# A change to a kernel

A Trainium2 kernel in raw Bass. Each change is traced through the code before it is run; then its result is given, and at the end why.

## The inputs

From the reference program:

~~~python
kernel_name = 'mk_gnn_resnorm_d2_gnn_r16_f9fbe6'
~~~

The reference program's inputs, by name, type and shape:

~~~text
x: float32 [6250, 256]
src: int32 [100000]
dst: int32 [100000]
edge_attr_194: float32 [100000, 194]
edge_weight: float32 [100000]
L0_gnn_W1: float32 [256, 256]
L0_gnn_b1: float32 [256]
L0_gnn_W2: float32 [256, 256]
L0_gnn_b2: float32 [256]
L1_gnn_Wq1: float32 [256, 256]
L1_gnn_bq1: float32 [256]
L1_gnn_Wk1: float32 [256, 256]
L1_gnn_bk1: float32 [256]
L1_gnn_Wv1: float32 [256, 256]
L1_gnn_bv1: float32 [256]
L1_gnn_We1: float32 [194, 256]
L1_gnn_Ws1: float32 [256, 256]
L1_gnn_bs1: float32 [256]
L1_gnn_Wq2: float32 [256, 256]
L1_gnn_bq2: float32 [256]
L1_gnn_Wk2: float32 [256, 256]
L1_gnn_bk2: float32 [256]
L1_gnn_Wv2: float32 [256, 256]
L1_gnn_bv2: float32 [256]
L1_gnn_We2: float32 [194, 256]
L1_gnn_Ws2: float32 [256, 256]
L1_gnn_bs2: float32 [256]
~~~

## The kernel

This version passes the check below. Parts that the changes do not touch are left out, as marked.

~~~python
from contextlib import ExitStack
import numpy as np
import concourse.bass as bass
from concourse import mybir
P = 128
D = 256
H = 4
C = D // H
KD = D // P
HV = C + 1
VALS = H * HV
BATCH = 16
# ... lines 13 to 19 left out
NODE_AHEAD = 5
# ... lines 21 to 23 left out
I32 = mybir.dt.int32
ALU = mybir.AluOpType
ACT = mybir.ActivationFunctionType
AXIS = mybir.AxisListType
class Shapes:
    def __init__(self, nodes, edges, attrs):
        self.nodes, self.edges, self.attrs = nodes, edges, attrs
        self.blocks = -(-nodes // P)
        self.rows = self.blocks * P
# ... lines 33 to 38 left out
        self.ka = -(-attrs // 32) * 16
        assert nodes <= NOWHERE and self.blocks + 1 <= P
class Phase:
    def __init__(self, nc, name):
        self.nc, self.name, self.stack = nc, name, ExitStack()
        self.signals = []
# ... lines 45 to 47 left out
    def sb(self, name, shape, dtype=F32):
        return self.stack.enter_context(self.nc.sbuf_tensor(f"{self.name}_{name}", shape, dtype))
    def psum(self, name):
        return self.stack.enter_context(self.nc.psum_tensor(f"{self.name}_{name}", [P, 512], F32))
    def sem(self, name):
        self.signals.append(self.nc.alloc_semaphore(name=f"{self.name}_{name}"))
        return self.signals[-1]
    def sems(self, name, n):
        return [self.sem(f"{name}{i}") for i in range(n)]
# ... lines 57 to 61 left out
def rows_of(table, index):
    return dict(in_=table, in_offset=bass.IndirectOffsetOnAxis(ap=index, axis=0))
class Numbers:
    def __init__(self, e, name, row, most):
        self.e, self.row, self.most = e, row, most
        self.regs = [e.alloc_register(name=f"{name}{n}") for n in range(4)]
    def at(self, i):
# ... lines 69 to 74 stand in the diff
    k = {}
    def sb(name, shape, dtype=F32):
        k[name] = keep.enter_context(nc.sbuf_tensor(name, shape, dtype))
        return k[name]
    ident = sb("ident", [P, P])
    iota = sb("iota", [P, P])
# ... lines 81 to 93 stand in the diff
        firsts = ph.sb("firsts", [B1, s.tiles])
        below = ph.sb("below", [B1, s.tiles])
# ... lines 96 to 106 left out
        count = ph.sb("count", [P, B])
        upto = ph.sb("upto", [P, B])
        shift = ph.sb("shift", [P, B])
# ... lines 110 to 116 stand in the diff
        tile_of = ph.sb("tile_of", [P, G], I32)
        dst_i = ph.sb("dst_i", [P, G, P], I32)
        src_i = ph.sb("src_i", [P, G, P], I32)
        w = ph.sb("w", [P, G, P])
# ... lines 121 to 130 stand in the diff
        single = ph.sb("single", [1, 2, S])
# ... lines 132 to 138 stand in the diff
            ph.sem(n) for n in ("tiles_found", "starts_made", "starts_spread", "reckoned"))
        floated, located, penned, turn_done, src_taken, others_taken = (
# ... lines 141 to 153 stand in the diff
                e.wait_ge(quad_down, 1)
                e.dma_start(quad_table, quad_rows[:]).then_inc(quad_stored, 16)
# ... lines 156 to 194 left out
            def _(e):
                e.wait_ge(ident_made, 2)
                e.wait_ge(starts_made, 4)
# ... lines 198 to 213 stand in the diff
                e.tensor_copy(firsts[:], firsts_i[:]).then_inc(tiles_found, 1)
# ... lines 215 to 269 left out
                e.tensor_scalar(tile_of[:], moved[:], float(s.tiles - 1), None, ALU.min).then_inc(reckoned, 1)
                e.tensor_scalar(quad[:, 3, :], moved[:], float(s.tiles - 1), None, ALU.min).then_inc(quad_set, 1)
# ... lines 272 to 279 stand in the diff
                    e.tensor_copy(src_f[:, g, :], src_i[:, g, :]).then_inc(floated, 1)
# ... lines 281 to 286 stand in the diff
                    e.wait_ge(penned, 2 * g + 1)
# ... lines 288 to 296 stand in the diff
                e.tensor_tensor(link[:, 1:S], quads[:, 0, 1:], quads[:, 1, 0:S - 1], ALU.is_equal).then_inc(linked, 1)
                e.wait_ge(linked, 3)
                e.tensor_tensor(link[:, 1:S], link[:, 1:S], same[:, 1:], ALU.mult).then_inc(linked, 1)
# ... lines 300 to 318 left out
class BlockProduct:
    def __init__(self, ph, s, cols, w, biases, table, psum):
        self.s, self.cols_table, self.table, self.psum = s, cols, table, psum
        self.w_table, self.biases = w, biases
        self.cols = ph.sb("block_cols", [P, 2, KD, P])
        self.w = ph.sb("block_w", [P, KD, D])
        self.bias = ph.sb("block_bias", [P, len(biases), D])
        self.rows = ph.sb("block_rows", [P, 2, D])
        self.cols_got, self.stored = ph.sems("block_cols_got", 2), ph.sems("block_stored", 2)
        self.w_got, self.bias_made, self.product_done, self.added = (
            ph.sem(n) for n in ("block_w_got", "block_bias_made", "block_product", "block_added"))
        self.due = {i: b for i in range(s.steps) for b in range(i * s.blocks // s.steps, (i + 1) * s.blocks // s.steps)}
    def load_weights(self, e):
        e.dma_start(self.w[:], self.w_table).then_inc(self.w_got, 16)
        for n, bias in enumerate(self.biases):
            e.dma_start(self.bias[:, n, :], bias.to_broadcast([P, D])).then_inc(self.w_got, 16)
        self.load(e, 0)
    def load(self, e, b):
        if b < self.s.blocks:
            if b >= 2:
                e.wait_ge(self.product_done, b - 1)
            e.dma_start(self.cols[:, b % 2, :, :], self.cols_table[:, :, b * P:(b + 1) * P]).then_inc(self.cols_got[b % 2], 16)
# ... lines 341 to 367 left out
def edge_pass_weighted(nc, k, t, s, own_table):
    T, AHEAD, R, SUMS = s.steps, 8, 6, 4
    with Phase(nc, "e0") as ph:
        x = ph.sb("x", [P, AHEAD, D])
        mask = ph.sb("mask", [P, R, P])
        own = BlockProduct(ph, s, t["x_cols"], t["w1"], [t["b1"], t["b2"]], own_table, ph.psum("own")[:, 0:D])
        sums = [ph.psum(f"sum{u}") for u in range(SUMS)]
        x_got = ph.sems("x_got", AHEAD)
        masked, summed, added = ph.sem("masked"), ph.sem("summed"), ph.sem("added")
        acc = k["acc"]
# ... lines 378 to 412 left out
                        e.tensor_scalar(mask[:, i % R, :], k["iota"][:], k["local"][:, i:i + 1], k["weight"][:, i:i + 1],
                                        ALU.is_equal, ALU.mult).then_inc(masked, 1)
# ... lines 415 to 423 left out
class NodeTools:
    def __init__(self, ph, n):
        self.n = n
        self.stats = ph.sb("stats", [P, n, 6])
        self.mv = ph.sb("mv", [P, n, 2])
        self.rs = ph.sb("rs", [P, n])
        self.eps = ph.sb("eps", [P, 1])
        self.eps_set, self.stats_done, self.spread_done, self.root_done, self.inverted, self.normal = (
            ph.sem(n) for n in ("eps_set", "stats_done", "spread_done", "root_done", "inverted", "normal"))
# ... lines 433 to 455 left out
class Turn:
    def __init__(self, ph, k, name):
        self.k = k
        self.psum = ph.psum(f"{name}_turn")
        self.cols = ph.sb(f"{name}_cols", [P, 2, KD, P])
        self.turned, self.copied = ph.sem(f"{name}_turned"), ph.sem(f"{name}_copied")
    def turn(self, e, b, x):
# ... lines 463 to 466 left out
    def copy(self, e, b):
        e.wait_ge(self.turned, b + 1)
        e.activation(self.cols[:, b % 2, :, :].rearrange("p a n -> p (a n)"), self.psum[:, 0:KD * P],
# ... lines 470 to 484 stand in the diff
        e.dma_start(self.bias[:], self.b_table[:, 0:3 * D].to_broadcast([P, 3 * D])).then_inc(self.w_got, 16)
    def store_cols(self, e, b):
        e.wait_ge(self.turn.copied, b + 1)
# ... lines 488 to 504 left out
    def add_bias(self, e, b, half):
# ... lines 506 to 509 left out
        if half == 0:
            if b >= 2:
                e.wait_ge(self.rows_stored[b % 2], 16 * (b // 2))
            e.tensor_tensor(self.rows[:, b % 2, :], self.psum[0][:], self.bias[:, lo:hi], ALU.add).then_inc(self.added[0], 1)
        else:
# ... lines 515 to 527 stand in the diff
        tools = NodeTools(ph, 2)
        w2 = ph.sb("w2", [P, KD, D])
        x = ph.sb("x", [P, NODE_AHEAD, D])
        own = ph.sb("own", [P, NODE_AHEAD, D])
# ... lines 532 to 534 left out
        x1 = ph.sb("x1", [P, 3, D])
# ... lines 536 to 542 stand in the diff
                                "floored", "flipped", "scaled", "zeroed"))
        def in_range(b):
            return 0 <= b < B
        with nc.Block() as block:
            @block.sync
            def _(e):
                def load(b):
                    u = b % NODE_AHEAD
                    if b >= NODE_AHEAD:
                        e.wait_ge(scaled, b - NODE_AHEAD + 1)
                    e.dma_start(x[:, u, :], t["x_rows"][b * P:(b + 1) * P, :]).then_inc(x_got[u], 16)
                    e.dma_start(own[:, u, :], own_table[b * P:(b + 1) * P, :]).then_inc(x_got[u], 16)
# ... lines 555 to 662 left out
class ConvRows:
    def __init__(self, ph, k, s, skip_table, n):
        self.k, self.s, self.n, self.skip_table = k, s, n, skip_table
        self.skip = ph.sb("skip", [P, NODE_AHEAD, D])
        self.rec = ph.sb("rec", [P, n, H])
        self.rows = ph.sb("rows", [P, n, D])
        self.skip_got = ph.sems("skip_got", NODE_AHEAD)
        self.bounded, self.flipped, self.divided, self.added = (
            ph.sem(n) for n in ("bounded", "flipped", "divided", "added"))
    def sums(self, b):
        return self.k["acc"][:, b * VALS:(b + 1) * VALS].rearrange("p (h c) -> p h c", h=H)
    def load(self, e, b):
        u = b % NODE_AHEAD
        if b >= NODE_AHEAD:
            e.wait_ge(self.added, b - NODE_AHEAD + 1)
        e.dma_start(self.skip[:, u, :], self.skip_table[b * P:(b + 1) * P, :]).then_inc(self.skip_got[u], 16)
# ... lines 679 to 686 left out
    def divide(self, e, b):
        u = b % self.n
        e.wait_ge(self.flipped, b + 1)
        e.tensor_tensor(self.rows[:, u, :].rearrange("p (h c) -> p h c", h=H), self.sums(b)[:, :, 0:C],
                        self.rec[:, u, :].unsqueeze(2).to_broadcast([P, H, C]), ALU.mult).then_inc(self.divided, 1)
    def add(self, e, b):
        u, v = b % self.n, b % NODE_AHEAD
# ... lines 694 to 705 stand in the diff
            @block.sync
            def _(e):
                project.load_weights(e)
# ... lines 709 to 755 left out
def node_pass_last(nc, k, t, s, skip_table, x1_table, out):
    B, N = s.blocks, 4
    with Phase(nc, "n2") as ph:
        tools = NodeTools(ph, N)
        conv = ConvRows(ph, k, s, skip_table, N)
        x1 = ph.sb("x1", [P, NODE_AHEAD, D])
        y = ph.sb("y", [P, N, D])
        x1_got, out_stored, summed = ph.sems("x1_got", NODE_AHEAD), ph.sems("out_stored", N), ph.sem("summed")
        rows = conv.rows
        pairs = [[b for b in (first, first + 1) if b < B] for first in range(0, B, 2)]
        with nc.Block() as block:
            @block.sync
            def _(e):
                def load(b):
                    u = b % NODE_AHEAD
                    conv.load(e, b)
                    if b >= NODE_AHEAD:
                        e.wait_ge(summed, b - NODE_AHEAD + 1)
                    e.dma_start(x1[:, u, :], x1_table[b * P:(b + 1) * P, :]).then_inc(x1_got[u], 16)
# ... lines 775 to 823 left out
            @block.scalar
# ... lines 825 to 835 stand in the diff
        we = ph.sb("we", [s.ka, 2, D])
        ea = ph.sb("ea", [s.ka, NE, 2 * P])
# ... lines 838 to 857 stand in the diff
        mx = ph.sb("mx", [P, P])
# ... lines 859 to 864 left out
        old = ph.sb("old", [1, H])
        scale = ph.sb("scale", [1, 2, H])
# ... lines 867 to 882 stand in the diff
        def skips_added(e, i):
# ... lines 884 to 889 stand in the diff
        with nc.Block() as block:
            @block.sync
            def _(e):
                tile = Numbers(e, f"{name}_tile", k["tile_row"], s.tiles - 1)
                def load_attrs(i):
                    n = tile.at(i)
                    if i >= NE:
                        e.wait_ge(e_done, i - NE + 1)
                    e.dma_start(ea[:, i % NE, :], t["attr_tiles"][bass.ds(n, 1), :, :].rearrange("o k c -> (o k) c")
# ... lines 899 to 905 stand in the diff
                    if j == 0:
                        e.wait_ge(cleared, 8)
# ... lines 908 to 922 left out
                for i in range(T):
# ... lines 924 to 929 left out
                    if i in skip.due:
                        skip.load(e, skip.due[i] + 1)
                        skip.store(e, skip.due[i])
# ... lines 933 to 966 stand in the diff
                    c, at = i // QUAD % 2, i % QUAD * P
                    e.matmul(pe_q[i % 2][:, 0:D], pick[:, c, at:at + P], rows, start=True, stop=True).then_inc(q_done, 1)
                def softmax(j, step, i):
                    if step == 0:
                        e.wait_ge(dots_done, (j + 1) * BATCH)
# ... lines 972 to 986 left out
                    elif step == 6:
                        e.wait_ge(mx_done, j + 1)
                        e.transpose(small[0:1, 0:RW], mx[:, 0:1], ident[:])
                        e.transpose(small[0:1, RW:2 * RW], mx[:, P - 1:P], ident[:]).then_inc(edge_rows, 1)
                    elif step == 7:
                        e.wait_ge(exp_done, j + 1)
# ... lines 993 to 1015 stand in the diff
                        if i >= BATCH + last:
                            e.wait_ge(ex_done, min((i - last) // BATCH, batches))
                        if i >= BATCH + before:
                            e.wait_ge(ends_down, min((i - before) // BATCH, batches))
                        skip.multiply(e, skip.due[i])
                    j, step = step_at(i)
                    if j is not None:
                        softmax(j, step, i)
                    if 0 <= i - LAG - 1 < T:
# ... lines 1025 to 1031 stand in the diff
                    e.memset(row[:], -BIG).then_inc(cleared, 1)
# ... lines 1033 to 1060 stand in the diff
                def backward(j, initial):
                    return e.tensor_tensor_scan(mx[:, ::-1], pen[:, j % 2, 1:P + 1][:, ::-1], fw[:, ::-1], initial,
                                                ALU.add, ALU.max)
                def softmax(j, step):
# ... lines 1065 to 1099 left out
                    elif step == 7:
# ... lines 1101 to 1109 left out
                        e.tensor_scalar(scale[:, j % 2, :], scale[:, j % 2, :], k["goes_on"][:, j:j + 1], None,
                                        ALU.mult).then_inc(drop_done, 1)
# ... lines 1112 to 1152 stand in the diff
                            e.wait_ge(back_done, j - 1)
                        e.activation(lr[:, j % 2, :], flat, ACT.Copy, scale=1.0 / float(np.sqrt(C))).then_inc(lr_done, 1)
                    elif step == 6:
                        e.wait_ge(less_max, j + 1)
                        e.activation(lr[:, j % 2, :], lr[:, j % 2, :], ACT.Exp).then_inc(exp_done, 1)
                    elif step == 7:
                        e.wait_ge(back_done, j + 1)
                        if j >= 2:
                            e.wait_ge(weighed, (j - 1) * BATCH)
                        e.activation(ex[:, j % 2, :, :].rearrange("p h r -> p (h r)"), back[:, 0:P],
# ... lines 1163 to 1190 stand in the diff
    singles = scratch("singles", [2, s.table])
    skip_of = [(cols[c], t[f"w_proj{c + 1}"][:, :, 3 * D:], t[f"b_proj{c + 1}"][:, 3 * D:], skip[c]) for c in (0, 1)]
# ... lines 1193 to 1202 stand in the diff
    s = Shapes(n, e, f)
# ... lines 1204 to 1244 left out
~~~

## The check

Each version is built for the chip and then run in the instruction-level simulator with its race detector on. The run must end, and the outputs must be finite and agree with the reference within bounds. A version can fail by a data race, a semaphore race, a deadlock, NaN or inf, wrong values, a read of memory that it has not written, or a refusal by the build. The simulator fills memory that was never written with NaN and refuses most reads of bytes that still belong to an earlier tile. The race detector takes semaphore waits and drains, with what follows from them, as order. Queue order serves between TensorE's matmuls and transposes, except in the row-tile case below; on another engine it does not order a compute instruction's write after an earlier compute instruction's read, whatever the distance. It also counts as data races, when nothing orders them, two engines on one PSUM bank and 32-partition quadrant, reads included; two matmuls from different row tiles of one tiling mode into one bank and quadrant; and two Pool instructions in which different Q7 cores both read or both write the same 16 partitions, the cores being counted from each operand's start partition. A wait on an engine's compute instruction covers its earlier compute instructions. Most reads of SBUF or PSUM bytes last written under another tensor's name are refused, padding included.

## Change 1, to the kernel above

~~~diff
--- before.py
+++ after.py
@@ -69,6 +69,9 @@
         if i % 4 == 0:
             self.e.load(self.regs, self.row[:, i:i + 4])
         return self.e.snap(self.regs[i % 4], min_val=0, max_val=self.most)
+    def only(self, i):
+        self.e.load(self.regs[0], self.row[:, i:i + 1])
+        return self.e.snap(self.regs[0], min_val=0, max_val=self.most)
 def tables(nc, keep, t, s, pens, locals16, singles):
     G, B, S = s.groups, s.blocks, s.table
     B1 = B + 1
@@ -81,13 +84,14 @@
     own = sb("own", [P, 1])
     src = sb("src", [P, S], I32)
     local = sb("local", [P, S])
-    weight = sb("weight", [P, S])
-    numbers = keep.enter_context(nc.sbuf_tensor("numbers", [65, S], I32))
-    tile_row, acc_row, q_row = (numbers[at:at + 1, :] for at in (0, 32, 64))
-    k.update(tile_row=tile_row, acc_row=acc_row, q_row=q_row)
+    target = sb("target", [P, S], I32)
+    numbers = keep.enter_context(nc.sbuf_tensor("numbers", [97, S], I32))
+    tile_row, acc_row, q_row, bank_row = (numbers[at:at + 1, :] for at in (0, 32, 64, 96))
+    k.update(tile_row=tile_row, acc_row=acc_row, q_row=q_row, bank_row=bank_row)
     goes_on = sb("goes_on", [1, s.batches])
     acc = sb("acc", [P, B * VALS])
-    sb("q", [P, B * D])
+    q = sb("q", [P, B * D])
+    weight = k["weight"] = q[:, 0:S]
     one = sb("one", [P, 1])
     with Phase(nc, "setup") as ph:
         firsts_i = ph.sb("firsts_i", [B1, s.tiles], I32)
@@ -110,7 +114,10 @@
         delta = ph.sb("delta", [P, B])
         past = ph.sb("past", [P, G, B])
         past_by = ph.sb("past_by", [P, G, B])
-        quad = ph.sb("quad", [P, 4, G])
+        quad = ph.sb("quad", [P, 5, G])
+        filled = ph.sb("filled", [P, B])
+        past_filled = ph.sb("past_filled", [P, G, B])
+        rank = ph.sb("rank", [1, S], I32)
         moved = ph.sb("moved", [P, G])
         before = ph.sb("before", [P, G])
         base = ph.sb("base", [P, G])
@@ -121,10 +128,11 @@
         dst = ph.sb("dst", [P, G, P])
         src_f = ph.sb("src_f", [P, G, P])
         loc = ph.sb("loc", [P, G, P])
+        inside = ph.sb("inside", [P, G, P])
         loc16 = ph.sb("loc16", [P, G, P], BF16)
         pen = ph.sb("pen", [P, G, P - 1])
-        quad_rows = ph.sb("quad_rows", [4 * G, P])
-        quads = ph.sb("quads", [1, 4, S])
+        quad_rows = ph.sb("quad_rows", [5 * G, P])
+        quads = ph.sb("quads", [1, 5, S])
         link = ph.sb("link", [1, S + 1])
         same = ph.sb("same", [1, S])
         link_pen = ph.sb("link_pen", [1, S + 1])
@@ -132,7 +140,7 @@
         spread, quad_up = ph.psum("spread"), ph.psum("quad_up")
         turned = [ph.psum("turned0"), ph.psum("turned1")]
         turned_src = [ph.psum("turned_src0"), ph.psum("turned_src1")]
-        quad_table = nc.dram_tensor("quad_table", [4 * G, P], F32, kind="Internal").ap()
+        quad_table = nc.dram_tensor("quad_table", [5 * G, P], F32, kind="Internal").ap()
         firsts_got, cut_got, rows_got = ph.sem("firsts_got"), ph.sem("cut_got"), ph.sems("rows_got", G)
         ident_made, counted_off, acc_clear = ph.sem("ident_made"), ph.sem("counted_off"), ph.sem("acc_clear")
         tiles_found, starts_made, starts_spread, reckoned = (
@@ -141,13 +149,13 @@
             ph.sem(n) for n in ("floated", "located", "penned", "turn_done", "src_taken", "others_taken"))
         quad_set, quad_turned, quad_down, quad_stored, quads_got = (
             ph.sem(n) for n in ("quad_set", "quad_turned", "quad_down", "quad_stored", "quads_got"))
-        linked, stored = ph.sem("linked"), ph.sem("stored")
+        linked, ranked, stored = ph.sem("linked"), ph.sem("ranked"), ph.sem("stored")
         with nc.Block() as block:
             @block.sync
             def _(e):
                 e.dma_start(firsts_i[:], t["dst_first"].to_broadcast([B1, s.tiles])).then_inc(firsts_got, 16)
                 for g in range(G):
-                    e.wait_ge(located, 2 * g + 2)
+                    e.wait_ge(located, 3 * g + 2)
                     e.dma_start(locals16[g * P:(g + 1) * P, :], loc16[:, g, :]).then_inc(stored, 16)
                     e.wait_ge(penned, 2 * g + 2)
                     e.dma_start(pens[g * P:(g + 1) * P, 1:P], pen[:, g, :]).then_inc(stored, 16)
@@ -198,16 +206,17 @@
                 e.matmul(spread[:, 0:B1], start_wide[:], ident[0:B1, 0:B1], start=True, stop=True).then_inc(starts_spread, 1)
                 for g in range(G):
                     if g >= 2:
-                        e.wait_ge(src_taken, g - 1)
+                        e.wait_ge(src_taken, 2 * g - 2)
                         e.wait_ge(others_taken, 2 * g - 2)
                     e.wait_ge(rows_got[g], 48)
                     e.wait_ge(floated, 2 * g + 2)
-                    e.wait_ge(located, 2 * g + 1)
+                    e.wait_ge(located, 3 * g + 3)
                     e.transpose(turned_src[g % 2][:, 0:P], src_f[:, g, :], ident[:])
+                    e.transpose(turned_src[g % 2][:, P:2 * P], inside[:, g, :], ident[:])
                     e.transpose(turned[g % 2][:, 0:P], loc[:, g, :], ident[:])
                     e.transpose(turned[g % 2][:, P:2 * P], w[:, g, :], ident[:]).then_inc(turn_done, 1)
-                e.wait_ge(quad_set, 2 * G + 2)
-                e.transpose(quad_up[0:4 * G, 0:P], quad[:].rearrange("p a g -> p (a g)"), ident[:]).then_inc(quad_turned, 1)
+                e.wait_ge(quad_set, 2 * G + 3)
+                e.transpose(quad_up[0:5 * G, 0:P], quad[:].rearrange("p a g -> p (a g)"), ident[:]).then_inc(quad_turned, 1)
             @block.vector
             def _(e):
                 e.wait_ge(firsts_got, 16)
@@ -272,8 +281,13 @@
                 e.tensor_reduce(before[:], past[:], AXIS.X, ALU.add).then_inc(reckoned, 1)
                 e.wait_ge(reckoned, 21)
                 e.tensor_scalar(quad[:, 2, :], before[:], float(B - 1), None, ALU.min).then_inc(quad_set, 1)
+                e.tensor_scalar(filled[:], count[:], 0.0, None, ALU.is_gt).then_inc(reckoned, 1)
                 e.tensor_scalar(base[:], before[:], float(B - 1), float(-P), ALU.min, ALU.mult).then_inc(reckoned, 1)
-                e.wait_ge(reckoned, 22)
+                e.wait_ge(reckoned, 23)
+                e.tensor_tensor(past_filled[:, :, 0:B - 1], past[:, :, 0:B - 1],
+                                filled[:, 0:B - 1].unsqueeze(1).to_broadcast([P, G, B - 1]), ALU.mult).then_inc(reckoned, 1)
+                e.wait_ge(reckoned, 24)
+                e.tensor_reduce(quad[:, 4, :], past_filled[:, :, 0:B - 1], AXIS.X, ALU.add).then_inc(quad_set, 1)
                 for g in range(G):
                     e.wait_ge(rows_got[g], 48)
                     e.tensor_copy(dst[:, g, :], dst_i[:, g, :]).then_inc(floated, 1)
@@ -281,6 +295,7 @@
                     e.wait_ge(floated, 2 * g + 2)
                     e.tensor_scalar(loc[:, g, :], dst[:, g, :], base[:, g:g + 1], None, ALU.add).then_inc(located, 1)
                     e.tensor_scalar(loc16[:, g, :], dst[:, g, :], base[:, g:g + 1], None, ALU.add).then_inc(located, 1)
+                    e.tensor_scalar(inside[:, g, :], dst[:, g, :], float(s.rows - 1), None, ALU.min).then_inc(located, 1)
                     e.tensor_tensor(pen[:, g, :], dst[:, g, 1:P], dst[:, g, 0:P - 1], ALU.not_equal).then_inc(penned, 1)
                     e.tensor_copy(quad[:, 0, g:g + 1], dst[:, g, 0:1]).then_inc(quad_set, 1)
                     e.tensor_copy(quad[:, 1, g:g + 1], dst[:, g, P - 1:P]).then_inc(quad_set, 1)
@@ -288,9 +303,15 @@
                     e.tensor_scalar(pen[:, g, :], pen[:, g, :], -BIG, None, ALU.mult).then_inc(penned, 1)
                     e.wait_ge(turn_done, g + 1)
                     e.tensor_copy(src[:, g * P:(g + 1) * P], turned_src[g % 2][:, 0:P]).then_inc(src_taken, 1)
+                    e.tensor_copy(target[:, g * P:(g + 1) * P], turned_src[g % 2][:, P:2 * P]).then_inc(src_taken, 1)
                 e.wait_ge(quad_turned, 1)
-                e.tensor_copy(quad_rows[:], quad_up[0:4 * G, 0:P]).then_inc(quad_down, 1)
+                e.tensor_copy(quad_rows[:], quad_up[0:5 * G, 0:P]).then_inc(quad_down, 1)
                 e.wait_ge(quads_got, 16)
+                e.tensor_copy(rank[:], quads[:, 4, :]).then_inc(ranked, 1)
+                e.wait_ge(ranked, 1)
+                e.tensor_scalar(rank[:], rank[:], 1, None, ALU.bitwise_and).then_inc(ranked, 1)
+                e.wait_ge(ranked, 2)
+                e.tensor_scalar(bank_row, rank[:], 512.0, None, ALU.mult)
                 e.memset(link[:], 0.0).then_inc(linked, 1)
                 e.tensor_tensor(same[:, 1:], quads[:, 2, 1:], quads[:, 2, 0:S - 1], ALU.is_equal).then_inc(linked, 1)
                 e.wait_ge(linked, 2)
@@ -470,15 +491,16 @@
                      ACT.Copy).then_inc(self.copied, 1)
 class Project:
     PARTS = (0, 2 * D), (2 * D, 3 * D)
-    def __init__(self, ph, k, s, t, conv, turn, kv_table, cols_table):
-        self.k, self.s, self.turn, self.kv_table, self.cols_table = k, s, turn, kv_table, cols_table
+    def __init__(self, ph, k, s, t, conv, turn, kv_table, q_table, cols_table):
+        self.k, self.s, self.turn, self.cols_table = k, s, turn, cols_table
+        self.kv_table, self.q_table = kv_table, q_table
         self.w_table, self.b_table = t[f"w_proj{conv}"], t[f"b_proj{conv}"]
         self.w = ph.sb("w_proj", [P, KD, 3 * D])
         self.bias = ph.sb("b_proj", [P, 3 * D])
         self.psum = [ph.psum("proj0"), ph.psum("proj1")]
         self.rows = ph.sb("proj_rows", [P, 2, 2 * D])
         self.rows_stored, self.cols_stored = ph.sems("proj_stored", 2), ph.sems("cols_stored", 2)
-        self.w_got = ph.sem("proj_w_got")
+        self.w_got, self.q_stored = ph.sem("proj_w_got"), ph.sem("q_stored")
         self.done, self.added = ph.sems("proj_done", 2), ph.sems("proj_added", 2)
     def load_weights(self, e):
         e.dma_start(self.w[:], self.w_table[:, :, 0:3 * D]).then_inc(self.w_got, 16)
@@ -515,13 +537,16 @@
             e.tensor_tensor(self.k["q"][:, b * D:(b + 1) * D], self.psum[1][:, 0:D], self.bias[:, lo:hi],
                             ALU.add).then_inc(self.added[1], 1)
     def store(self, e, b):
+        e.wait_ge(self.added[1], b + 1)
+        e.dma_start(self.q_table[b * P:(b + 1) * P, :], self.k["q"][:, b * D:(b + 1) * D]).then_inc(self.q_stored, 16)
         e.wait_ge(self.added[0], b + 1)
         e.dma_start(self.kv_table[b * P:(b + 1) * P, :], self.rows[:, b % 2, :]).then_inc(self.rows_stored[b % 2], 16)
     def all_stored(self, e):
+        e.wait_ge(self.q_stored, 16 * self.s.blocks)
         for u in range(2):
             e.wait_ge(self.rows_stored[u], 16 * ((self.s.blocks - u + 1) // 2))
             e.wait_ge(self.cols_stored[u], 16 * ((self.s.blocks - u + 1) // 2))
-def node_pass_resnorm(nc, k, t, s, own_table, x1_table, kv_table, cols_table):
+def node_pass_resnorm(nc, k, t, s, own_table, x1_table, kv_table, q_table, cols_table):
     B = s.blocks
     acc = k["acc"]
     with Phase(nc, "n0") as ph:
@@ -536,7 +561,7 @@
         ss = ph.sb("ss", [P, 2])
         lin = [ph.psum("lin0"), ph.psum("lin1")]
         turn_y, turn_x = Turn(ph, k, "y"), Turn(ph, k, "x")
-        project = Project(ph, k, s, t, 1, turn_x, kv_table, cols_table)
+        project = Project(ph, k, s, t, 1, turn_x, kv_table, q_table, cols_table)
         x_got, x1_stored = ph.sems("x_got", NODE_AHEAD), ph.sems("x1_stored", 3)
         w_got, y_done, lin_done, summed, leaked, squared, norm_done, floored, flipped, scaled, zeroed = (
             ph.sem(n) for n in ("w_got", "y_done", "lin_done", "summed", "leaked", "squared", "norm_done",
@@ -694,12 +719,12 @@
         e.wait_ge(self.divided, b + 1)
         e.wait_ge(self.skip_got[v], 16 * (b // NODE_AHEAD + 1))
         e.tensor_tensor(self.rows[:, u, :], self.rows[:, u, :], self.skip[:, v, :], ALU.add).then_inc(self.added, 1)
-def node_pass_hidden(nc, k, t, s, skip_table, kv_table, cols_table):
+def node_pass_hidden(nc, k, t, s, skip_table, kv_table, q_table, cols_table):
     B = s.blocks
     with Phase(nc, "n1") as ph:
         conv = ConvRows(ph, k, s, skip_table, 2)
         turn = Turn(ph, k, "h")
-        project = Project(ph, k, s, t, 2, turn, kv_table, cols_table)
+        project = Project(ph, k, s, t, 2, turn, kv_table, q_table, cols_table)
         rectified, zeroed = ph.sem("rectified"), ph.sem("zeroed")
         rows = conv.rows
         with nc.Block() as block:
@@ -825,11 +850,13 @@
             def _(e):
                 for b in range(B):
                     tools.root(e, b)
-def edge_pass_attention(nc, name, k, t, s, w_edge, kv_rows, pens, locals16, singles, skip_of):
+def edge_pass_attention(nc, name, k, t, s, w_edge, kv_rows, q_rows, pens, locals16, singles, skip_of):
     CH, QUAD = 8, 4
     PACE = 2
     LAG = BATCH + 8 * PACE
-    NV, NG, NE, R = LAG + 4, 6, 6, 4
+    NV, NG, NE, R = LAG + 4, 5, 5, 4
+    BY_GATHER = (3, 6, 7)
+    PICKED = (0, 1, 2, 4, 5)
     T, batches = s.steps, s.batches
     ident, acc = k["ident"], k["acc"]
     with Phase(nc, name) as ph:
@@ -838,20 +865,22 @@
         kv = ph.sb("kv", [P, NG, 2 * D])
         kvj = ph.sb("kvj", [P, 2 + NV, H, HV])
         vals = ph.sb("vals", [P, R, VALS])
-        mask = ph.sb("mask", [P, R, P])
-        apart = ph.sb("apart", [P, 2, P])
+        mask = ph.sb("mask", [P, 2 * QUAD, P])
+        apart = ph.sb("apart", [P, QUAD * P])
+        q_got_rows = ph.sb("q_got_rows", [P, len(BY_GATHER), D])
+        nought = ph.sb("nought", [1, P], BF16)
         spots = ph.sb("spots", [P, 2, CH * P], BF16)
         pick = ph.sb("pick", [P, 2, QUAD * P])
         logit = ph.sb("logit", [P, 2, H, ROWS])
         ex = ph.sb("ex", [P, 2, H, ROWS])
         pe_e = [ph.psum("e0"), ph.psum("e1")]
         pe_q = [ph.psum("q0"), ph.psum("q1")]
-        sums = [ph.psum("sum0"), ph.psum("sum1")]
+        sums = ph.stack.enter_context(nc.psum_tensor(f"{name}_sums", [P, 1024], F32))
         back, small = ph.psum("back"), ph.psum("small")
         cols, w_skip, b_skip, skip_table = skip_of
         skip = BlockProduct(ph, s, cols, w_skip, [b_skip], skip_table, back[:, 2 * P:2 * P + D])
         flat = small[:, 2 * RW:2 * RW + P]
-        factor = [bank[:, 3 * P:3 * P + H] for bank in sums]
+        factor = pe_q[1][:, D:D + H]
         pen = ph.sb("pen", [P, 2, P + 1])
         lr = ph.sb("lr", [P, 2, P])
         fw = ph.sb("fw", [P, P])
@@ -867,16 +896,17 @@
         rescale = ph.sb("rescale", [P, H])
         kv_got, ea_got, runs_got, spots_got = (
             ph.sems("kv_got", NG), ph.sems("ea_got", NE), ph.sems("runs_got", 2), ph.sems("spots_got", 2))
-        w_got, cleared, ones_set = ph.sem("w_got"), ph.sem("cleared"), ph.sem("ones_set")
-        e_done, q_done, kvj_done, dots_done, picked, apart_done = (
-            ph.sem(n) for n in ("e_done", "q_done", "kvj_done", "dots_done", "picked", "apart_done"))
+        w_got, cleared, ones_set, nought_set = (ph.sem(n) for n in ("w_got", "cleared", "ones_set", "nought_set"))
+        e_done, q_done, kj_done, vj_done, dots_done, picked, apart_done = (
+            ph.sem(n) for n in ("e_done", "q_done", "kj_done", "vj_done", "dots_done", "picked", "apart_done"))
+        q_got = ph.sems("q_got", len(BY_GATHER))
         flat_done, lr_done, fw_done, mx_inner = (ph.sem(n) for n in ("flat_done", "lr_done", "fw_done", "mx_inner"))
         ends_up, rows_in, outs_done = (ph.sem(n) for n in ("ends_up", "rows_in", "outs_done"))
         across, ends_down, mx_done, less_max = (ph.sem(n) for n in ("across", "ends_down", "mx_done", "less_max"))
         exp_done, edge_rows, back_done, ex_done = (ph.sem(n) for n in ("exp_done", "edge_rows", "back_done", "ex_done"))
         drop_done, scale_done, history, drop_set = (ph.sem(n) for n in ("drop_done", "scale_done", "history", "drop_set"))
         factor_done, factor_set, rescaled = ph.sem("factor_done"), ph.sem("factor_set"), ph.sem("rescaled")
-        masked, weighed, summed, added = ph.sem("masked"), ph.sem("weighed"), ph.sem("summed"), ph.sem("added")
+        masked, weighed, summed, taken = ph.sem("masked"), ph.sem("weighed"), ph.sem("summed"), ph.sem("taken")
         def step_at(i):
             j, step = i // BATCH - 1, i % BATCH
             return (j, step // PACE) if 0 <= j < batches and step % PACE == 0 else (None, None)
@@ -884,6 +914,8 @@
             done = sum(at <= i for at in skip.due)
             if done:
                 e.wait_ge(skip.added, done)
+        def picks_before(i):
+            return i // 8 * len(PICKED) + sum(r < i % 8 for r in PICKED)
         def by_head(row):
             return row.rearrange("p (h r) -> p h r", h=H)[:, :, 1:1 + BATCH]
         END = T + LAG + 3
@@ -899,7 +931,7 @@
                                 ).then_inc(ea_got[i % NE], 16)
                 def load_spots(c):
                     if c >= 2:
-                        e.wait_ge(picked, (c - 1) * CH // QUAD)
+                        e.wait_ge(apart_done, (c - 1) * CH // QUAD)
                     e.dma_start(spots[:, c % 2, :], locals16[c * CH:(c + 1) * CH, :].rearrange("s c -> (s c)").unsqueeze(0)
                                 .to_broadcast([P, CH * P])).then_inc(spots_got[c % 2], 16)
                 def load_runs(j):
@@ -933,34 +965,45 @@
                 skip.all_stored(e)
             @block.gpsimd
             def _(e):
-                def pick_rows(c):
-                    e.wait_ge(spots_got[c // 2 % 2], 16 * (c // 4 + 1))
-                    if c >= 2:
-                        e.wait_ge(q_done, (c - 1) * QUAD)
-                    e.tensor_scalar(pick[:, c % 2, :], spots[:, c // 2 % 2, c % 2 * QUAD * P:(c % 2 + 1) * QUAD * P],
-                                    k["own"][:, 0:1], None, ALU.is_equal).then_inc(picked, 1)
                 e.memset(kvj[:], 1.0).then_inc(ones_set, 1)
                 for i in range(T):
                     u = i % NG
-                    if i % QUAD == 2:
-                        pick_rows(i // QUAD)
                     if i >= NG:
-                        e.wait_ge(kvj_done, i - NG + 1)
+                        e.wait_ge(vj_done, i - NG + 1)
                     e.indirect_dma_start(out=kv[:, u, :], out_offset=None,
                                          **rows_of(kv_rows, k["src"][:, i:i + 1])).then_inc(kv_got[u], 16)
+                    if i % 8 in BY_GATHER:
+                        v = BY_GATHER.index(i % 8)
+                        if i >= 8:
+                            e.wait_ge(dots_done, i - 7)
+                        e.indirect_dma_start(out=q_got_rows[:, v, :], out_offset=None,
+                                             **rows_of(q_rows, k["target"][:, i:i + 1])).then_inc(q_got[v], 16)
                 e.wait_ge(ones_set, 1)
             @block.tensor
             def _(e):
                 chosen = Numbers(e, f"{name}_chosen", k["q_row"], (s.blocks - 1) * D)
+                banks, bank = Numbers(e, f"{name}_banks", k["bank_row"], 512), 0
                 def edge_product(i):
                     e.wait_ge(ea_got[i % NE], 16 * (i // NE + 1))
                     if i >= 2:
-                        e.wait_ge(kvj_done, i - 1)
+                        e.wait_ge(kj_done, i - 1)
+                        e.wait_ge(vj_done, i - 1)
                     e.matmul(pe_e[i % 2][:, 0:D], ea[:, i % NE, 0:P], we[:, 0, :], start=True, stop=False)
                     e.matmul(pe_e[i % 2][:, 0:D], ea[:, i % NE, P:2 * P], we[:, 1, :],
                              start=False, stop=True).then_inc(e_done, 1)
+                def factors(i):
+                    n = i - LAG - 1
+                    if 0 < n < T and n % BATCH == 0:
+                        j = n // BATCH
+                        e.wait_ge(masked, n // QUAD + 1)
+                        e.wait_ge(drop_set, j)
+                        e.wait_ge(dots_done, min(i - 1, T))
+                        e.matmul(factor, mask[0:1, n % (2 * QUAD), :], scale[0:1, j % 2, :],
+                                 start=True, stop=True).then_inc(factor_done, 1)
                 def query(i):
                     rows = k["q"][:, bass.ds(chosen.at(i), D)]
+                    if i % 8 not in PICKED:
+                        return
                     e.wait_ge(picked, i // QUAD + 1)
                     if i >= 2:
                         e.wait_ge(dots_done, i - 1)
@@ -993,23 +1036,32 @@
                         e.wait_ge(ends_down, j + 1)
                         skips_added(e, i)
                         e.transpose(back[:, 0:P], lr[:, j % 2, :], ident[:]).then_inc(back_done, 1)
+                def clear(at):
+                    e.matmul(sums[:, bass.ds(at + 508, 1)], nought[0:1, :], nought[0:1, 0:1], start=True, stop=True)
                 def sum_up(n):
-                    j = n // BATCH
-                    e.wait_ge(masked, n + 1)
-                    if n >= 2:
-                        e.wait_ge(added, n - 1)
-                    if n % BATCH == 0 and j:
-                        e.wait_ge(drop_set, j)
-                        e.matmul(factor[n % 2], mask[0:1, n % R, :], scale[0:1, j % 2, :], start=True, stop=True).then_inc(factor_done, 1)
+                    nonlocal bank
+                    if n == 0:
+                        e.wait_ge(nought_set, 1)
+                        clear(0)
+                        clear(512)
+                    else:
+                        e.wait_ge(taken, n)
+                        clear(512 - bank)
+                    bank = banks.at(n)
+                    e.wait_ge(masked, n // QUAD + 1)
                     e.wait_ge(weighed, n + 1)
-                    e.matmul(sums[n % 2][:, 0:VALS], mask[:, n % R, :], vals[:, n % R, :],
-                             start=True, stop=True).then_inc(summed, 1)
+                    if n % BATCH == 0 and n:
+                        e.wait_ge(rescaled, n // BATCH)
+                    e.matmul(sums[:, bass.ds(bank, VALS)], mask[:, n % (2 * QUAD), :], vals[:, n % R, :],
+                             start=False, stop=True, skip_group_check=True).then_inc(summed, 1)
                 e.wait_ge(w_got, 16)
                 edge_product(0)
                 query(0)
                 for i in range(END):
                     if i + 1 < T:
                         edge_product(i + 1)
+                    factors(i + 1)
+                    if i + 1 < T:
                         query(i + 1)
                     if i in skip.due:
                         last, before = 7 * PACE + 1, 5 * PACE + 1
@@ -1025,7 +1077,8 @@
                         sum_up(i - LAG - 1)
             @block.vector
             def _(e):
-                where = Numbers(e, f"{name}_where", k["acc_row"], (s.blocks - 1) * VALS)
+                banks = Numbers(e, f"{name}_dve_banks", k["bank_row"], 512)
+                e.memset(nought[:], 0.0).then_inc(nought_set, 1)
                 e.memset(logit[:], 0.0).then_inc(cleared, 1)
                 e.memset(pen[:], 0.0).then_inc(cleared, 1)
                 for row in (over, row_f, row_b, out_f, out_b, old):
@@ -1033,28 +1086,37 @@
                 e.wait_ge(cleared, 8)
                 e.wait_ge(ones_set, 1)
                 skip.make_bias(e)
+                def take_factors(i):
+                    n = i - LAG - 1
+                    if 0 < n < T and n % BATCH == 0:
+                        e.wait_ge(factor_done, n // BATCH)
+                        e.tensor_scalar(rescale[:], factor, 1.0, None, ALU.add).then_inc(factor_set, 1)
                 def logits(i):
                     j, r = i // BATCH, i % BATCH + 1
                     e.wait_ge(kv_got[i % NG], 16 * (i // NG + 1))
                     e.wait_ge(e_done, i + 1)
                     if i >= 2:
                         e.wait_ge(dots_done, i - 1)
+                    e.tensor_tensor(kvj[:, i % 2, :, 0:C], kv[:, i % NG, 0:D].rearrange("p (h c) -> p h c", h=H),
+                                    pe_e[i % 2][:, 0:D].rearrange("p (h c) -> p h c", h=H), ALU.add).then_inc(kj_done, 1)
                     if i >= NV:
                         e.wait_ge(weighed, i - NV + 1)
-                    ka, va = i % 2, 2 + i % NV
-                    by_head_kv = "p t (h c) -> p t h c"
-                    e.tensor_tensor(kvj[:, ka:va + 1:va - ka, :, 0:C],
-                                    kv[:, i % NG, :].rearrange("p (t d) -> p t d", t=2).rearrange(by_head_kv, h=H),
-                                    pe_e[i % 2][:, 0:D].unsqueeze(1).to_broadcast([P, 2, D]).rearrange(by_head_kv, h=H),
-                                    ALU.add).then_inc(kvj_done, 1)
-                    e.wait_ge(kvj_done, i + 1)
-                    e.wait_ge(q_done, i + 1)
+                    e.tensor_tensor(kvj[:, 2 + i % NV, :, 0:C], kv[:, i % NG, D:].rearrange("p (h c) -> p h c", h=H),
+                                    pe_e[i % 2][:, 0:D].rearrange("p (h c) -> p h c", h=H), ALU.add).then_inc(vj_done, 1)
+                    e.wait_ge(kj_done, i + 1)
+                    if i % 8 in PICKED:
+                        e.wait_ge(q_done, picks_before(i) + 1)
+                        q = pe_q[i % 2][:, 0:D]
+                    else:
+                        v = BY_GATHER.index(i % 8)
+                        e.wait_ge(q_got[v], 16 * (i // 8 + 1))
+                        q = q_got_rows[:, v, :]
+                    take_factors(i)
                     if j >= 2:
                         e.wait_ge(flat_done, j - 1)
                     for h in range(H):
-                        hs = slice(h * C, h * C + C)
-                        dot = e.tensor_tensor_reduce(kvj[:, ka, h, 0:C], kvj[:, ka, h, 0:C], pe_q[i % 2][:, hs], 1.0, 0.0,
-                                                     ALU.mult, ALU.add, logit[:, j % 2, h, r:r + 1])
+                        dot = e.tensor_tensor_reduce(kvj[:, i % 2, h, 0:C], kvj[:, i % 2, h, 0:C], q[:, h * C:(h + 1) * C],
+                                                     1.0, 0.0, ALU.mult, ALU.add, logit[:, j % 2, h, r:r + 1])
                     dot.then_inc(dots_done, 1)
                 def forward(j, initial):
                     return e.tensor_tensor_scan(fw[:], pen[:, j % 2, 0:P], lr[:, j % 2, :], initial, ALU.add, ALU.max)
@@ -1112,41 +1174,58 @@
                         e.tensor_copy(old[:], final)
                         e.wait_ge(outs_done, j + 1)
                         e.tensor_copy(row_f[:].rearrange("p (h r) -> p h r", h=H)[:, :, 0], final).then_inc(history, 1)
-                def drop_less_one(n):
+                def drop_less_one(j):
+                    e.wait_ge(scale_done, j + 1)
+                    e.tensor_scalar(scale[:, j % 2, :], scale[:, j % 2, :], -1.0, None, ALU.add).then_inc(drop_set, 1)
+                def make_masks(c):
+                    if c >= 2:
+                        e.wait_ge(summed, (c - 1) * QUAD)
+                    at = c % 2 * QUAD
+                    e.tensor_tensor(mask[:, at:at + QUAD, :], k["iota"][:].unsqueeze(1).to_broadcast([P, QUAD, P]),
+                                    k["local"][:, c * QUAD:(c + 1) * QUAD].unsqueeze(2).to_broadcast([P, QUAD, P]),
+                                    ALU.is_equal).then_inc(masked, 1)
+                def rescale_sums(n):
                     j = n // BATCH
-                    if n % BATCH == 0 and j:
-                        e.wait_ge(scale_done, j + 1)
-                        e.tensor_scalar(scale[:, j % 2, :], scale[:, j % 2, :], -1.0, None, ALU.add).then_inc(drop_set, 1)
-                def add_sums(n):
-                    j = n // BATCH
-                    rows = acc[:, bass.ds(where.at(n), VALS)]
-                    if n:
-                        e.wait_ge(added, n)
-                    e.wait_ge(summed, n + 1)
-                    if n % BATCH == 0 and j:
-                        e.tensor_scalar(rescale[:], factor[n % 2], 1.0, None, ALU.add).then_inc(factor_set, 1)
-                        e.wait_ge(factor_set, j)
-                        by_node = rows.rearrange("p (h c) -> p h c", h=H)
-                        e.tensor_tensor(by_node, by_node, rescale[:].unsqueeze(2).to_broadcast([P, H, HV]),
-                                        ALU.mult).then_inc(rescaled, 1)
-                        e.wait_ge(rescaled, j)
-                    e.tensor_tensor(rows, rows, sums[n % 2][:, 0:VALS], ALU.add).then_inc(added, 1)
+                    by_node = sums[:, bass.ds(banks.only(n - 1), VALS)].rearrange("p (h c) -> p h c", h=H)
+                    e.wait_ge(factor_set, j)
+                    e.wait_ge(taken, n)
+                    e.tensor_tensor(by_node, by_node, rescale[:].unsqueeze(2).to_broadcast([P, H, HV]),
+                                    ALU.mult).then_inc(rescaled, 1)
                 for i in range(END):
                     if i < T:
                         logits(i)
-                    if 0 <= i - LAG - 2 < T:
-                        add_sums(i - LAG - 2)
+                    else:
+                        take_factors(i)
+                    n = i - LAG - 1
+                    if 0 < n < T and n % BATCH == 0:
+                        rescale_sums(n)
                     if i in skip.due:
                         skip.add(e, skip.due[i])
                     j, step = step_at(i)
                     if j is not None:
                         softmax(j, step)
-                    if 0 <= i - LAG < T:
-                        drop_less_one(i - LAG)
+                    n = i - LAG + 1
+                    if 0 <= n < T and n % QUAD == 0:
+                        make_masks(n // QUAD)
+                    if 0 < n < T and n % BATCH == 0:
+                        drop_less_one(n // BATCH)
             @block.scalar
             def _(e):
-                for i in range(END):
-                    j, step = step_at(i)
+                where = Numbers(e, f"{name}_where", k["acc_row"], (s.blocks - 1) * VALS)
+                banks = Numbers(e, f"{name}_act_banks", k["bank_row"], 512)
+                def pick_rows(c):
+                    wide = (3, 2)[c % 2] * P
+                    e.wait_ge(spots_got[c // 2 % 2], 16 * (c // 4 + 1))
+                    if c:
+                        e.wait_ge(picked, c)
+                    e.activation(apart[:, 0:wide], spots[:, c // 2 % 2, c % 2 * QUAD * P:c % 2 * QUAD * P + wide], ACT.Square,
+                                 bias=k["own"][:, 0:1], scale=-1.0).then_inc(apart_done, 1)
+                    e.wait_ge(apart_done, c + 1)
+                    if c >= 2:
+                        e.wait_ge(q_done, picks_before((c - 1) * QUAD))
+                    e.activation(pick[:, c % 2, 0:wide], apart[:, 0:wide], ACT.Relu, bias=k["one"][:, 0:1],
+                                 scale=-1.0).then_inc(picked, 1)
+                def softmax(j, step):
                     if step == 0:
                         e.wait_ge(flat_done, j + 1)
                         if j >= 2:
@@ -1163,28 +1242,39 @@
                                      ACT.Copy).then_inc(ex_done, 1)
                         e.wait_ge(drop_done, 2 * j + 2)
                         e.activation(scale[:, j % 2, :], scale[:, j % 2, :], ACT.Exp).then_inc(scale_done, 1)
-                    n = i - LAG
-                    if 0 <= n < T:
-                        b, r = n // BATCH, n % BATCH + 1
-                        if n >= 2:
-                            e.wait_ge(masked, n - 1)
-                        e.activation(apart[:, n % 2, :], k["iota"][:], ACT.Square, bias=k["local"][:, n:n + 1],
-                                     scale=-1.0).then_inc(apart_done, 1)
-                        e.wait_ge(apart_done, n + 1)
-                        if n >= R:
-                            e.wait_ge(summed, n - R + 1)
-                        e.activation(mask[:, n % R, :], apart[:, n % 2, :], ACT.Relu, bias=k["one"][:, 0:1],
-                                     scale=-1.0).then_inc(masked, 1)
-                        e.wait_ge(ex_done, b + 1)
-                        for h in range(H):
-                            by_weight = e.activation(vals[:, n % R, h * HV:(h + 1) * HV], kvj[:, 2 + n % NV, h, :], ACT.Copy,
-                                                     scale=ex[:, b % 2, h, r:r + 1])
-                        by_weight.then_inc(weighed, 1)
+                def weigh(n):
+                    b, r = n // BATCH, n % BATCH + 1
+                    e.wait_ge(ex_done, b + 1)
+                    e.wait_ge(vj_done, n + 1)
+                    if n >= R:
+                        e.wait_ge(summed, n - R + 1)
+                    for h in range(H):
+                        by_weight = e.activation(vals[:, n % R, h * HV:(h + 1) * HV], kvj[:, 2 + n % NV, h, :], ACT.Copy,
+                                                 scale=ex[:, b % 2, h, r:r + 1])
+                    by_weight.then_inc(weighed, 1)
+                def take(n):
+                    rows, bank = acc[:, bass.ds(where.at(n), VALS)], sums[:, bass.ds(banks.at(n), VALS)]
+                    e.wait_ge(summed, n + 1)
+                    if n:
+                        e.wait_ge(taken, n)
+                    e.activation(rows, bank, ACT.Copy).then_inc(taken, 1)
+                pick_rows(0)
+                for i in range(END):
+                    if 0 <= i - LAG - 2 < T:
+                        take(i - LAG - 2)
+                    if i % QUAD == 1 and i // QUAD + 1 < T // QUAD:
+                        pick_rows(i // QUAD + 1)
+                    j, step = step_at(i)
+                    if j is not None:
+                        softmax(j, step)
+                    if 0 <= i - LAG < T:
+                        weigh(i - LAG)
 def build(nc, t, s, out):
     def scratch(name, shape, dtype=F32):
         return nc.dram_tensor(name, shape, dtype, kind="Internal").ap()
     own, x1 = scratch("own_rows", [s.rows, D]), scratch("x1_rows", [s.rows, D])
     kv = [scratch(f"kv{c}", [s.rows, 2 * D]) for c in (1, 2)]
+    q = [scratch(f"q_rows{c}", [s.rows, D]) for c in (1, 2)]
     cols = [scratch(f"cols{c}", [P, KD, s.rows]) for c in (1, 2)]
     skip = [scratch(f"skip{c}", [s.rows, D]) for c in (1, 2)]
     pens, locals16 = scratch("pens", [s.table, P + 2]), scratch("locals16", [s.table, P], BF16)
@@ -1193,10 +1283,10 @@
     with ExitStack() as keep:
         k = tables(nc, keep, t, s, pens, locals16, singles)
         edge_pass_weighted(nc, k, t, s, own)
-        node_pass_resnorm(nc, k, t, s, own, x1, kv[0], cols[0])
-        edge_pass_attention(nc, "e1", k, t, s, t["w_edge1"], kv[0], pens, locals16, singles, skip_of[0])
-        node_pass_hidden(nc, k, t, s, skip[0], kv[1], cols[1])
-        edge_pass_attention(nc, "e2", k, t, s, t["w_edge2"], kv[1], pens, locals16, singles, skip_of[1])
+        node_pass_resnorm(nc, k, t, s, own, x1, kv[0], q[0], cols[0])
+        edge_pass_attention(nc, "e1", k, t, s, t["w_edge1"], kv[0], q[0], pens, locals16, singles, skip_of[0])
+        node_pass_hidden(nc, k, t, s, skip[0], kv[1], q[1], cols[1])
+        edge_pass_attention(nc, "e2", k, t, s, t["w_edge2"], kv[1], q[1], pens, locals16, singles, skip_of[1])
         node_pass_last(nc, k, t, s, skip[1], x1, out)
 def lay_out(x, src, dst, edge_attr_194, edge_weight, L0_gnn_W1, L0_gnn_b1, L0_gnn_W2, L0_gnn_b2, **conv):
     n, e, f = x.shape[0], src.shape[0], edge_attr_194.shape[1]
~~~

### Trace

1. Hunks in order.
- `Numbers.only` loads one register.
- `tables`: `target` is new, `numbers` grows to 97 partitions with `bank_row` at 96, and `weight` becomes `q[:, 0:S]`.
- Setup: `quad`, `quad_rows`, `quads` and `quad_table` go from 4 to 5 planes; `filled`, `past_filled`, `rank`, `inside` and `ranked` are new; `located` counts 3 per group and `src_taken` 2.
- `Project` stores q to `q_table` under `q_stored`.
- Attention: `NG` and `NE` become 5; steps 3, 6, 7 of 8 gather q; `sums` is one [P, 1024] PSUM tensor; `factor` moves to `pe_q[1][:, D:D+H]`; `mask` has 8 slots; picks move from gpsimd to scalar, masks to vector, `take` to scalar; `kvj_done` splits into `kj_done` and `vj_done`.
- `build` passes q tables.

2. Setup counts. `before` brings `reckoned` to 21, `filled` to 22, `base` to 23, `past_filled` to 24; the waits are 21, 23, 24, so `base` is complete before the loop reads it. `quad_set` has planes 2, 3 and 4 plus 2G, and the wait is `2 * G + 3`. Per group `loc`, `loc16`, `inside` give 3g+1, 3g+2, 3g+3; sync waits 3g+2 for `loc16` and tensor waits 3g+3 for `inside`. At g=2 the tensor queue waits `src_taken` 2, both copies of group 0. All agree.

3. `bank_row`. `rank` is written by `tensor_copy`, waited at `ranked` 1, masked with 1, waited at 2, then multiplied by 512 into partition 96. It has no increment, but its readers are in later Blocks, as with the other number rows. The DMA filling `quads` is left out, so its plane count is not visible.

4. Is the `weight` alias safe? It carries the name `q`, is read in e0, and `q` is first overwritten in n0, a later phase. It needs S ≤ B*256, which holds for any usual edge density. `target` holds min(dst, rows-1), so gather indices stay inside `[s.rows, D]`. Every row is stored: `store` waits `added[1]` b+1 before its DMA, and `all_stored` waits `16 * blocks`, a full count.

5. Does a gathered q differ from a picked one? For edges outside the step's block, the pick gave 0 and the gather gives a real row. `pen` separates runs by dst, and the mask drops those edges from the sum, so the result for the block's nodes is unchanged.

6. Picks. Chunk 0 covers residues 0, 1, 2 (`wide` 3P), chunk 1 covers 4, 5 (2P), which are positions 0 and 1; `at` fits. `pick_rows(2)` waits `picks_before(4)` = 3, all queries of chunk 0. `apart` is single: Square of c waits `picked` c, Relu waits `apart_done` c+1. `load_spots(c)` waits `apart_done` 2(c-1), the last Square on chunk c-2. Square of own − spot, then Relu(1−d²), gives exactly 1 or 0 for integers. bf16 values beyond 256 round but cannot fall inside 0..127.

7. q waits. For i=8, `picks_before` is 5 and the wait is 6. For i=11, slot 0 waits `q_got[0]` 32; its gather waited `dots_done` 4, the reader at i=3. `query(i)` reuses `pe_q[i % 2]` after `dots_done` i-1.

8. `factor` in the bank of `pe_q[1]`: can PE write while vector reads? The step is i'=33+16j, odd and 1 mod 8, therefore always picked while i'<T. `factors(i')` waits `dots_done` i'-1, so logits(i'-2) is finished with the bank. `query(i')` then writes the same bank, but `logits` waits `q_done` for that query before `take_factors(i)`. The next odd picked query is i'+4, after `dots_done` i'+3. In the tail no query runs; the following factor matmul comes after a `sum_up` that waited `rescaled`, which follows `factor_set`. The collision rule by bank and quadrant stays satisfied. `query`'s start=True clears bits, not the factor's data.

9. Accumulating in `sums`. Step 0 clears both banks with K=1 zero matmuls at columns 508 and 1020, outside 0:260. At n the bank opposite to bank(n-1) is cleared after `taken` n. The Trainium skill's PSUM page says start clears the whole 2 KiB bank's bits over the written quadrants, and a later flagless matmul overwrites where clear. M=128, so all four quadrants are cleared. A new block must then have the opposite bank: `rank` counts filled blocks before it, so consecutive visited blocks alternate, with an empty block skipped. Padding steps clip to block B-1 and count only 0..B-2, so they keep that block's parity. `nonlocal bank` is the previous value when `clear(512 - bank)` runs, and `banks.at` comes afterwards.

10. Rescale, n=16: vector at i=49 waits `factor_set` 1 and `taken` 16, then multiplies bank(15). PE's concurrent clear is in the other bank. The sum matmul waits `rescaled` 1. The next clear comes after that. A vector write leaves the written bits alone, so accumulation continues. If step 16 starts a new block, the old bank has been copied and is cleared at 17 anyway. The instruction has one PSUM input, fp32 out. `rescale` is rewritten only after the next `factor_done`, which PE issues after waiting `rescaled`, so the write after read is ordered.

11. `take(n)` copies the running block total over acc after `summed` n+1 and `taken` n; PE's `sum_up(n+1)` waits `taken` n+1. The last take is at i=T+33, inside END=T+35.

12. Masks. `make_masks(c)` at vector i=4c+31 waits `summed` 4(c-1), freeing chunk c-2; `factors` reads precede `sum_up` on PE, so they are covered. Sum 4c-5 is at PE i=4c+28, earlier, with no cycle.

13. kvj: kj at i waits `dots_done` i-1. vj waits `weighed` i-35, done at scalar i-4. `weigh` waits `vj_done` n+1 and `summed` n-3. The kv gather waits `vj_done` i-4, which covers the earlier kj read.

14. Deadlock at n=16. Vector 47 waits `scale_done` 2 from scalar 46, whose take(12) needs PE 45. PE 48 runs factors(49) after vector 47, then `sum_up(15)`; scalar 49 takes 15; vector 49 rescales; PE 49 sums 16. Every edge goes forward. For picks, query(4m) at PE 4m-1 needs scalar 4m-3, whose take needs PE 4m-4. This also goes forward. The sync line calling `load_spots` is left out.

15. PSUM: e0, e1, q0, q1, two for sums, back, small make eight banks. A dynamic slice is 0..260 or 512..772, or the clear's one column 508 or 1020, inside one bank each time. SBUF growth in attention is about 3 KiB. `only` passes a single register to `load`, whose acceptance no printed line shows.

16. Weighing. No unordered pair, starved wait or wrong bank was found. The riskiest new access is the factor read beside queries in `pe_q[1]`, closed by `e.wait_ge(q_done, picks_before(i) + 1)` ahead of `take_factors(i)`. What remains are builder matters around register offsets and the unseen DMA lines. The forecast is a pass.

Verdict before the run: it passes the check (chance of passing: 79 in 100).

### Result

The version passed the check. It also gave the right result on a Trainium2 chip.

## Why change 1 passed

A near version deadlocked:

~~~text
DeadlockException: Deadlock detected!
simulate(): machine quiescent with 5 timeline(s) still parked — deadlock:
  Core 0: DVE is stuck at I-75642 (EventSemaphore, just before kernel.py:1186): e1_factor_set (Sem156) is 49 and must be >= 50. Everything found on this core that adds to it has run; DVE I-75391 (TensorScalarPtr, kernel.py:1108) is the last in program order.
  Core 0: PE is stuck at I-179084 (FusedRegOps, just before kernel.py:1053): e1_rescaled (Sem157) is 49 and must be >= 50. DVE I-75643 (TensorTensor, kernel.py:1186) would add 1, but comes 2 instructions after I-75642, where DVE is stuck; 1 more instruction would add to it.
[cut]
~~~

From that version to this one:

~~~diff
--- before.py
+++ after.py
@@ -992,4 +992,13 @@
                     e.matmul(pe_e[i % 2][:, 0:D], ea[:, i % NE, P:2 * P], we[:, 1, :],
                              start=False, stop=True).then_inc(e_done, 1)
+                def factors(i):
+                    n = i - LAG - 1
+                    if 0 < n < T and n % BATCH == 0:
+                        j = n // BATCH
+                        e.wait_ge(masked, n // QUAD + 1)
+                        e.wait_ge(drop_set, j)
+                        e.wait_ge(dots_done, min(i - 1, T))
+                        e.matmul(factor, mask[0:1, n % (2 * QUAD), :], scale[0:1, j % 2, :],
+                                 start=True, stop=True).then_inc(factor_done, 1)
                 def query(i):
                     rows = k["q"][:, bass.ds(chosen.at(i), D)]
@@ -1000,11 +1009,4 @@
                         e.wait_ge(dots_done, i - 1)
                     c, at = i // QUAD % 2, i % QUAD * P
-                    n = i - LAG - 1
-                    if 0 < n < T and n % BATCH == 0:
-                        j = n // BATCH
-                        e.wait_ge(masked, n // QUAD + 1)
-                        e.wait_ge(drop_set, j)
-                        e.matmul(factor, mask[0:1, n % (2 * QUAD), :], scale[0:1, j % 2, :],
-                                 start=True, stop=True).then_inc(factor_done, 1)
                     e.matmul(pe_q[i % 2][:, 0:D], pick[:, c, at:at + P], rows, start=True, stop=True).then_inc(q_done, 1)
                 def softmax(j, step, i):
@@ -1059,4 +1061,6 @@
                     if i + 1 < T:
                         edge_product(i + 1)
+                    factors(i + 1)
+                    if i + 1 < T:
                         query(i + 1)
                     if i in skip.due:
@@ -1083,4 +1087,9 @@
                 e.wait_ge(ones_set, 1)
                 skip.make_bias(e)
+                def take_factors(i):
+                    n = i - LAG - 1
+                    if 0 < n < T and n % BATCH == 0:
+                        e.wait_ge(factor_done, n // BATCH)
+                        e.tensor_scalar(rescale[:], factor, 1.0, None, ALU.add).then_inc(factor_set, 1)
                 def logits(i):
                     j, r = i // BATCH, i % BATCH + 1
@@ -1103,8 +1112,5 @@
                         e.wait_ge(q_got[v], 16 * (i // 8 + 1))
                         q = q_got_rows[:, v, :]
-                    n = i - LAG - 1
-                    if 0 < n < T and n % BATCH == 0:
-                        e.wait_ge(factor_done, n // BATCH)
-                        e.tensor_scalar(rescale[:], factor, 1.0, None, ALU.add).then_inc(factor_set, 1)
+                    take_factors(i)
                     if j >= 2:
                         e.wait_ge(flat_done, j - 1)
@@ -1189,8 +1195,8 @@
                     if i < T:
                         logits(i)
+                    else:
+                        take_factors(i)
                     n = i - LAG - 1
-                    if n >= T:
-                        pass
-                    elif n > 0 and n % BATCH == 0:
+                    if 0 < n < T and n % BATCH == 0:
                         rescale_sums(n)
                     if i in skip.due:
~~~

The place where it could most easily have broken is the tail, after the last edge step. The drop factor for batch j belongs to n = 16j, and `n = i - LAG - 1` with LAG = 32 puts it at i = 16j + 33. The condition `0 < n < T` can hold while i is already T or more.

In the near version the factor matmul sat in `query`, called in the loop only under `if i + 1 < T`, and its reader sat in `logits`, called only under `if i < T`. `rescale_sums(n)` still ran in the tail. The message fits: `e1_factor_set` is 49 and must be 50, and all its increments have run. Factor 49 is due at i = 817, factor 50 (n = 800) at i = 833; one further rescale (n = 816) remains, so T lies in 818 to 832. PE stands at `e.wait_ge(rescaled, n // BATCH)`, the consequence.

This version calls `factors(i + 1)` outside the T test and adds `else:` / `take_factors(i)`. `e.wait_ge(dots_done, min(i - 1, T))` keeps the tail wait reachable: at i = 849 the uncapped count, 848, would exceed T. That cap's absence was not run. The deciding rule comes from the code and message: a wait needs increments that are issued up to the count it waits for, in the tail too.

The trace in hindsight. Steps 8 and 14 carry the forecast: step 8's bank ordering for `factor` and step 14's schedule around n = 16. Step 14 walks only a batch well inside the loop, and step 8, after "In the tail no query runs", only orders the following factor matmul behind `rescaled`. Neither counts the increments of `factors(i + 1)` and the `else` branch for i ≥ T, where the near version stopped; step 16 names the `q_done` wait as the key line instead. So the main risk was only partly closed.

Step 4's S ≤ B*256 was a guess, step 15 left `load` of one register open, and steps 3 and 14 noted left-out DMA lines. The pass settles these for the tested shapes, and the chip run gave the right result.

To carry over. When a producer lagging behind the main loop is put inside a helper called only for i < T, count its increments in the tail against the consumer's waits there, and check that any wait count in the tail is capped at what is ever issued.
